# A change to a kernel

A Trainium2 kernel in raw Bass. Each change is traced through the code before it is run; then its result is given, and at the end why.

## The inputs

From the reference program:

~~~python
kernel_name = 'mk_hybrid_d1_jaxref_r8_8fa225'
~~~

The reference program's inputs, by name, type and shape:

~~~text
L0_attn_a_hidden_states: float32 [4, 512, 128]
L0_attn_a_ln1_g: float32 [128]
L0_attn_a_ln1_b: float32 [128]
L0_attn_a_wq: float32 [128, 128]
L0_attn_a_bq: float32 [128]
L0_attn_a_wk: float32 [128, 128]
L0_attn_a_bk: float32 [128]
L0_attn_a_wv: float32 [128, 128]
L0_attn_a_bv: float32 [128]
L0_attn_a_wproj: float32 [128, 128]
L0_attn_a_bproj: float32 [128]
L0_attn_a_ln2_g: float32 [128]
L0_attn_a_ln2_b: float32 [128]
L0_attn_a_w1: float32 [128, 512]
L0_attn_a_b1: float32 [512]
L0_attn_a_w2: float32 [512, 128]
L0_attn_a_b2: float32 [128]
L0_attn_b_Wq: float32 [128, 128]
L0_attn_b_bq: float32 [128]
L0_attn_b_Wk: float32 [128, 128]
L0_attn_b_bk: float32 [128]
L0_attn_b_Wv: float32 [128, 128]
L0_attn_b_bv: float32 [128]
L0_attn_b_Wo: float32 [128, 128]
L0_attn_b_bo: float32 [128]
L0_ffn_W1: float32 [8, 512, 128]
L0_ffn_W2: float32 [8, 128, 512]
L0_ffn_Wr: float32 [8, 128]
~~~

## The kernel

This version passes the check below. Parts that the changes do not touch are left out, as marked.

~~~python
from contextlib import ExitStack
import numpy as np
import concourse.bass as bass
from concourse import mybir
F32 = mybir.dt.float32
BF16 = mybir.dt.bfloat16
ALU = mybir.AluOpType
ACT = mybir.ActivationFunctionType
AXX = mybir.AxisListType.X
P = 128
B, S, D = 4, 512, 128
NT = B * S // P
TB = S // P
EPS = 1e-5
NH, HD, WIN = 16, 8, 64
STEP = WIN // 2
PAD = WIN // 4
SP_ = S + 2 * PAD
HALF = SP_ // 2
NG = 4
PIECES = 4
NPAIR = NH // 2
UNITS = [(k, odd) for k in range(TB) for odd in range(2)]
C0 = [P * k + STEP * odd for k, odd in UNITS]
NU = len(UNITS)
VW = HD + 1
SCALE_A = float(HD) ** -0.5
NW = (S - P) // (P // 2) + 1
SCALE_B = float(1.0 / np.sqrt(8))
NE, DFF = 8, 512
KF = DFF // P
DA = 4 * D
FA = DA // P
COLS = {}
# ... lines 35 to 37 left out
NC_ = sum(w for _, w in COLS.values())
PRIMED = {
# ... lines 40 to 72 left out
class Steps:
    def __init__(self, eng, sem, per, base=0):
        self.eng, self.sem, self.per, self.base, self.n = eng, sem, per, base, 0
    def begin(self, turn):
        self.turn, self.n = turn, 0
    def did(self, ins):
        ins.then_inc(self.sem, 1)
        self.n += 1
    def settle(self):
        self.eng.wait_ge(self.sem, self.turn * self.per + self.base + self.n)
    def end(self):
        assert self.n == self.per, (self.sem, self.n)
def program(nc, a, out):
    ctx = ExitStack()
    with ctx:
        def sb(name, shape, dt=F32):
            return ctx.enter_context(nc.sbuf_tensor(name, shape, dt))
        def sem(name):
            return ctx.enter_context(nc.semaphore(name))
        PS = ctx.enter_context(nc.psum_tensor("PS", [P, 8, 512], F32))
        X = sb("X", [P, NT, D])
        CST = sb("CST", [P, NC_])
        def cst(name):
            o, w = COLS[name]
            return CST[:, o:o + w]
        ident = cst("ident")
        WQ, WK, WV = sb("WQ", [P, D]), sb("WK", [P, D]), sb("WV", [P, D])
        WP, WVP = sb("WP", [64, 2, D]), sb("WVP", [P, D])
        W1A, W2A = sb("W1A", [P, DA]), sb("W2A", [P, FA, D])
        COLA = sb("COLA", [P, 4])
        B1A = sb("B1A", [P, FA])
        ROWS = sb("ROWS", [1, 5, D])
        BVA = sb("BVA", [64, 2])
        WQB, WKB, WVB, WOB = (sb(n, [P, D]) for n in ("WQB", "WKB", "WVB", "WOB"))
        COLB = sb("COLB", [P, 3])
        WRN, WRT = sb("WRN", [NE, D]), sb("WRT", [P, NE])
        W1R, W2R = sb("W1R", [P, NE * KF, D]), sb("W2R", [P, NE, DFF])
        WA = sb("WA", [P, 2, NE, DFF], BF16)
        WB = sb("WB", [P, 2, NE, KF, D], BF16)
        ONES = sb("ONES", [1, P])
# ... lines 113 to 116 left out
        BIASROW = sb("BIASROW", [1, 2, D])
        ST6, T3, MV = sb("ST6", [P, NT, 6]), sb("T3", [P, 4, NT]), sb("MV", [P, NT, 2])
        SM, VE, NHALF = sb("SM", [P, 4, NT]), sb("VE", [P, NT]), sb("NHALF", [P, NT])
        XN, XZ, HZ = (sb(n, [P, TB, D]) for n in ("XN", "XZ", "HZ"))
        XT = sb("XT", [P, SP_])
        QF = sb("QF", [P, 4, HALF])
        HI = sb("HI", [P, 2, HALF], BF16)
        QK = sb("QK", [P, 2, NG, SP_], BF16)
        QKM = sb("QKM", [P, 2, NG, 4, SP_], BF16)
        VB = sb("VB", [P, NU, 2, NPAIR, 2, 2, VW], BF16)
        NM = sb("NM", [P, 2, NH])
        R = sb("R", [P, 2, NH, WIN], BF16)
        PH, PL = sb("PH", [P, 2, NH * WIN], BF16), sb("PL", [P, 2, NH * WIN], BF16)
        PF = sb("PF", [P, 2, NH * WIN])
        DEN = sb("DEN", [P, 2, 2, NPAIR])
        C = sb("C", [P, 2, 2, NPAIR * HD])
        CTE, CTO = sb("CTE", [64, 2, SP_]), sb("CTO", [64, 2, SP_])
        RES2, HT = sb("RES2", [P, TB, D]), sb("HT", [P, S])
        H1 = sb("H1", [P, FA, S])
        FT = QK[:].rearrange("p m g c -> p (m g c)").bitcast(F32)[:, 0:B * S].rearrange("p (c s) -> p c s", s=S)
        FH, FL = (QKM[:, i].rearrange("p g h c -> p (g h c)")[:, 0:NT * P] for i in range(2))
        PR, PRE = sb("PR", [P, NT, NE]), sb("PRE", [P, NT, NE])
        CAND, TOP = (PF[:, i, 0:3 * NT * NE].rearrange("p (r j e) -> p r j e", j=NT, e=NE) for i in range(2))
        REST, SE = sb("REST", [P, NT, NE]), sb("SE", [P, NT, NE])
        GS = sb("GS", [P, 6, NT])
        GATE = sb("GATE", [P, NT, NE])
        XR = [W1R[:, NE * KF - NT + TB * c:NE * KF - NT + TB * c + TB, :] for c in range(B - 1)] + [XZ[:]]
        HF = W1R[:].rearrange("p (c k a) d -> p c k (a d)", c=2, k=KF)
        HH, HL = (W2R[:, 4 * i:4 * i + 4, :].bitcast(BF16).rearrange("p (c a) (g s) -> p c (a g) s", c=2, s=S)
                  for i in range(2))
        XBT, QB, KB, OT = (H1[:, i, :] for i in range(4))
        window = "p (w c) -> p w c"
        VN, PN, PT = (x.rearrange(window, c=P)[:, 0:NW, :] for x in
                      (PH[:].rearrange("p k c -> p (k c)").bitcast(F32), PF[:, 0, :], PF[:, 1, :]))
        BM, BS = sb("BM", [P, 2, NW]), sb("BS", [P, 2, NW])
        s = {n: sem(n) for n in (
            "ld_const", "ld_x", "ld_x_rest", "ld_qk", "ld_attn", "ld_router", "ld_w1", "ld_w2", "ld_rows",
            "pool_consts", "qk_weights", "qkm_zero", "ones_ready", "nhalf_ready", "bias_ps", "bias_ready",
            "bias_row_ps", "bias_row",
            "wt_ps", "wt_hi", "wt_lo", "wr_ps", "wr_ready",
            "a_steps", "p_steps", "h_steps", "h_var", "h_rstd", "a_xz", "a_xt_ps", "a_xt", "a_qk_ps", "a_qf", "a_qk", "a_mask",
            "a_v_ps", "a_vh", "a_vl", "a_s", "a_nm", "a_r", "a_st", "a_ph", "a_pf", "a_pl",
            "a_o", "a_c", "a_ct_ps", "a_ct", "a_proj_ps", "a_pl_pool", "a_res2", "a_hz", "a_ht_ps",
            "a_ht", "a_h_ps", "a_h1", "a_y_ps", "a_x",
            "f_steps", "f_xz", "f_xt_ps", "f_ft", "f_fl", "f_lg_ps", "f_lg", "f_gate", "f_exp", "a_var", "a_rstd", "f_var", "f_rstd", "b_var", "b_rstd",
            "f_z", "f_hf", "f_hh", "f_hl", "f_y", "f_x",
            "b_steps", "b_in_steps", "b_xz", "b_xt_ps", "b_xt", "b_qk_ps", "b_qk", "b_s", "b_m", "b_p", "b_pn",
            "b_pt_ps", "b_pt", "b_v_ps", "b_v", "b_o", "b_ot", "b_y_ps", "b_x",
            "out_done")}
        ctx.enter_context(nc.allow_non_contiguous_dma(reason="small columns of biases"))
        block = ctx.enter_context(nc.Block())
        @block.sync
        def _(sp):
            def load(dst, src, name):
                sp.dma_start(dst, src).then_inc(s[name], 16)
            xv = a["x"].rearrange("b (t p) d -> p (b t) d", p=P)
            col = "(p o) -> p o"
            row = "(o d) -> o d"
            load(X[:, 0:TB, :], xv[:, 0:TB, :], "ld_x")
# ... lines 176 to 200 left out
        LD_QK, LD_ROWS, LD_ATTN = 16 * 6, 16 * 10, 16 * 8
# ... lines 202 to 207 left out
            def rstd(k, name, n, c=TB, o=0):
                pool.wait_ge(s[name + "_var"], n)
                nc.gpsimd.tensor_tensor(SM[:, k, o:o + c], VE[:, o:o + c], NHALF[:, o:o + c], ALU.pow) \
                    .then_inc(s[name + "_rstd"], 1)
# ... lines 212 to 231 left out
            def unit_bias(turn, u):
                buf = u % 2
                pool.wait_ge(s["a_nm"], 1 + turn * 2 * NU + 2 * u + 2)
                if u >= 2:
                    pool.wait_ge(s["a_st"], 1 + turn * 2 * NU + 2 * (u - 1))
                else:
                    pool.wait_ge(s["a_st"], 1 + turn * 2 * NU)
                nc.gpsimd.tensor_tensor(
                    R[:, buf], NM[:, buf].unsqueeze(2).to_broadcast([P, NH, WIN]),
                    I64B[:].unsqueeze(1).to_broadcast([P, NH, WIN]), ALU.mult).then_inc(s["a_r"], 1)
            def probabilities_lo(b, u):
                pool.wait_ge(s["a_pf"], 1 + b * 2 * NU + 2 * u + 2)
                half = slice(512, 1024)
                nc.gpsimd.tensor_tensor(PL[:, u % 2, half], PF[:, u % 2, half], PH[:, u % 2, half], ALU.subtract) \
                    .then_inc(s["a_pl_pool"], 1)
            def units(b, last=False):
                for t in range(NU + 1):
                    if t < NU:
                        unit_bias(b, t)
                    if t:
                        probabilities_lo(b, t - 1)
                    if not last and t == 4:
                        rstd(0, "a", b * 2 + 3)
                    if not last and t == 5:
                        rstd(1, "a", b * 2 + 4)
# ... lines 257 to 269 left out
        FIRST_BANKS = (5, (4, 5) * 8)
        LATER_BANKS = (0, (1, 0) * 2 + (4, 5) * 6)
        EARLY = 4
        XT_BANK = ((4, 5, 4, 6), (6, 4, 5, 6))
        POOL_CONSTS, QK_WEIGHTS = 8, 8
        NWT = 2 * NE
        @block.tensor
        def _(pe):
# ... lines 278 to 280 left out
            def tr(dst, src, n=P):
                return nc.tensor.transpose(dst, src, ident[0:n, 0:n])
            def transpose_weights(i):
                e, second = i % NE, i // NE
                if e == 0:
                    pe.wait_ge(s["ld_w2" if second else "ld_w1"], 16)
                if i >= 4:
                    pe.wait_ge(s["wt_lo"], i - 3)
                for k in range(KF):
                    src = W2R[:, e, k * P:k * P + P] if second else W1R[:, e * KF + k, :]
                    last = tr(PS[:, i % 4, k * P:k * P + P], src)
                last.then_inc(s["wt_ps"], 1)
            def x_t(b, banks):
                pe.wait_ge(s["a_xz"], (b + 1) * TB)
                pe.wait_ge(s["a_nm"], 1 + b * 2 * NU)
                for j in range(TB):
                    last = tr(PS[:, banks[0], j * P:j * P + P], XZ[:, j, :])
                last.then_inc(s["a_xt_ps"], 1)
            def project_qk(b, blocks, banks):
                for n in blocks:
                    if n == 0:
                        pe.wait_ge(s["a_xt"], (b + 1) * 3)
                    if n == EARLY:
                        pe.wait_ge(s["a_c"], 1 + b * 2 * NU)
                    if n >= 2:
                        pe.wait_ge(s["a_qf"], b * 16 + n - 1)
                    m, g, h = n // 8, n // 2 % 4, n % 2
                    mm(PS[:, banks[1][n], 0:HALF], WQK3[:, m, g, :], XT[:, h * HALF:(h + 1) * HALF],
                       start=True, stop=True).then_inc(s["a_qk_ps"], 1)
            def units(b, steps, last=False):
                def scores(u):
                    for k in range(2):
                        pe.wait_ge(s["a_nm"], 1 + b * 2 * NU + max(0, 2 * u + k - 1) if u else b * 2 * NU)
                        for g in (2 * k, 2 * k + 1):
                            for w in range(2):
                                c = C0[u] + WIN * w
                                o = PS[64 * w:64 * w + 64, k, (g % 2) * 256:(g % 2) * 256 + 256]
                                last = mm(o, QK[:, 0, g, c:c + WIN], QKM[:, 1, g, :, c:c + WIN],
                                          start=g % 2 == 0, stop=g % 2 == 1, skip_group_check=True)
                        last.then_inc(s["a_s"], 1)
                def values(u):
                    if u:
                        pe.wait_ge(s["a_vl"], b * 2 * NU + 2 * u)
                    mm(PS[:, 6, 0:D], XT[:, C0[u]:C0[u] + P], WVP[:], start=True, stop=True) \
                        .then_inc(s["a_v_ps"], 1)
                def scores_t(u):
                    pe.wait_ge(s["a_r"], 1 + b * NU + u + 1)
                    for k in range(2):
                        pe.wait_ge(s["a_pf"], 1 + b * 2 * NU + (2 * (u - 1) + k + 1 if u else 0))
                        mm(PS[:, 2 + k, :], WONEB[:], R[:, u % 2, 8 * k:8 * k + 8, :], start=True, stop=False,
                           skip_group_check=True)
# ... lines 332 to 338 left out
                def weighted(u):
# ... lines 340 to 342 left out
                    pe.wait_ge(s["a_vl"], b * 2 * NU + 2 * u + 2)
                    pe.wait_ge(s["a_c"], 1 + b * 2 * NU + (2 * (u - 1) if u >= 2 else 0))
                    n = 4 * VW
                    for p in range(NPAIR):
# ... lines 347 to 353 left out
                def context_t(u):
                    pe.wait_ge(s["a_c"], 1 + b * 2 * NU + 2 * (u + 1))
                    pe.wait_ge(s["a_ct"], 1 + b * 2 * NU + 2 * u)
                    if u == 0:
                        pe.wait_ge(s["a_res2"], 1 + b)
                    tr(PS[:, 7, 0:P], C[:, u % 2].rearrange("q w c -> q (w c)")).then_inc(s["a_ct_ps"], 1)
# ... lines 360 to 376 left out
            def project(b):
                pe.wait_ge(s["a_ct"], 1 + (b + 1) * 2 * NU)
                for j in range(TB):
                    o = PS[:, 6, j * D:j * D + D]
                    mm(o, ONES[:], BIASROW[:, 0, :], start=True, stop=False)
                    for hh in range(2):
                        for ct in (CTE, CTO):
                            last = mm(o, ct[:, hh, PAD + j * P:PAD + j * P + P], WP[:, hh, :], start=False,
                                      stop=hh == 1 and ct is CTO)
                last.then_inc(s["a_proj_ps"], 1)
            def h_t(b):
                pe.wait_ge(s["a_hz"], (b + 1) * TB)
                for j in range(TB):
                    last = tr(PS[:, 7, j * P:j * P + P], HZ[:, j, :])
                last.then_inc(s["a_ht_ps"], 1)
            def hidden_a(b, f):
                if f == 0:
                    pe.wait_ge(s["a_ht"], b + 1)
                mm(PS[:, f, :], W1A[:, f * P:f * P + P], HT[:], start=True, stop=True).then_inc(s["a_h_ps"], 1)
            def output_a(b, tiles):
                pe.wait_ge(s["a_h1"], (b + 1) * FA)
                for j in tiles:
                    o = PS[:, 7, j * D:j * D + D]
                    mm(o, ONES[:], ROWS[:, 3, :], start=True, stop=False)
                    for k in range(FA):
                        last = mm(o, H1[:, k, j * P:j * P + P], W2A[:, k, :], start=False, stop=k == FA - 1)
                if j == TB - 1:
                    last.then_inc(s["a_y_ps"], 1)
            def route_x_t(f, c):
                pe.wait_ge(s["f_xz"], f * NT + (c + 1) * TB)
                if c >= 2:
                    pe.wait_ge(s["f_fl"], f * B + 1)
                for j in range(TB):
                    last = tr(PS[:, XT_BANK[f][c], j * P:j * P + P], XR[c][:, j, :])
                last.then_inc(s["f_xt_ps"], 1)
            def experts(f):
                def hidden(e, c, blocks=range(KF)):
                    i = f * NE * B + e * B + c
                    for k in blocks:
                        if isinstance(e, int) and e == 0 and c == 0:
                            pe.wait_ge(s["f_hh"], 1 + f * NE * B * KF)
                        else:
                            pe.wait_ge(s["f_hh"], 1 + i * KF - KF + k + 1)
                        o = PS[:, k, :]
                        wh, wl = WA[:, 0, e, k * P:k * P + P], WA[:, 1, e, k * P:k * P + P]
                        xh, xl = FH[:, c * S:c * S + S], FL[:, c * S:c * S + S]
                        mm(o, wh, xh, start=True, stop=False)
                        mm(o, wh, xl, start=False, stop=False)
                        mm(o, wl, xh, start=False, stop=True).then_inc(s["f_z"], 1)
                def outputs(e, c):
                    i = f * NE * B + e * B + c
                    pe.wait_ge(s["f_hl"], (i + 1) * KF)
                    pe.wait_ge(s["f_x"], i + 1)
                    for j in range(TB):
                        o = PS[:, 4 + c % 2, j * D:j * D + D]
                        for k in range(KF):
                            hh, hl = HH[:, c % 2, k, j * P:j * P + P], HL[:, c % 2, k, j * P:j * P + P]
                            mm(o, hh, WB[:, 0, e, k, :], start=k == 0, stop=False)
                            mm(o, hh, WB[:, 1, e, k, :], start=False, stop=False)
                            last = mm(o, hl, WB[:, 0, e, k, :], start=False, stop=k == KF - 1)
                    last.then_inc(s["f_y"], 1)
                def logits(c):
                    pe.wait_ge(s["f_ft"], f * B + c + 1)
                    for j in range(TB):
                        t = c * TB + j
                        last = mm(PS[:, 7, t * NE:t * NE + NE], FT[:, c, j * P:j * P + P], WRT[:], start=True,
                                  stop=True)
                    if c == B - 1:
                        last.then_inc(s["f_lg_ps"], 1)
                pe.wait_ge(s["f_fl"], f * B + 1)
                hidden(0, 0)
                if f:
                    route_x_t(f, 2)
                pe.wait_ge(s["f_fl"], f * B + 2)
                pe.wait_ge(s["b_x"], 1 + B) if f else pe.wait_ge(s["a_res2"], 1 + B)
                for k in range(KF):
                    hidden(0, 1, (k,))
                    if k < B - 1:
                        logits(k)
                route_x_t(f, B - 1)
                pe.wait_ge(s["f_fl"], f * B + 3)
                outputs(0, 0)
                logits(B - 1)
                hidden(0, 2)
                pe.wait_ge(s["f_fl"], (f + 1) * B)
                with pe.Fori(0, NE - 1) as e:
                    for c in range(B):
                        outputs(e if c < B - 1 else e + 1, (c + 1) % B)
                        hidden(e if c < B - 3 else e + 1, (c + 3) % B)
                outputs(NE - 1, 1)
                hidden(NE - 1, B - 1)
                for c in range(2, B):
                    outputs(NE - 1, c)
# ... lines 470 to 491 left out
            units(0, (0, 1))
            with pe.Fori(0, B - 1) as b:
                units(b, range(2, NU + 3))
                project_qk(b + 1, (4, 5), LATER_BANKS)
# ... lines 496 to 510 left out
            project(B - 1)
            route_x_t(0, 0)
            h_t(B - 1)
            for f in range(FA):
                hidden_a(B - 1, f)
            route_x_t(0, 1)
            route_x_t(0, 2)
            output_a(B - 1, range(TB))
            experts(0)
            def at(w):
                return w // 4, slice(w % 4 * P, w % 4 * P + P)
            def b_x_t(b):
                pe.wait_ge(s["b_xz"], (b + 1) * TB)
                for j in range(TB):
                    last = tr(PS[:, 6, j * P:j * P + P], XZ[:, j, :])
                last.then_inc(s["b_xt_ps"], 1)
            def b_qk(b):
                pe.wait_ge(s["b_xt"], b + 1)
                pe.wait_ge(s["b_x"], b + 1 if isinstance(b, int) else b)
                mm(PS[:, 7, :], WQB[:], XBT, start=True, stop=True).then_inc(s["b_qk_ps"], 1)
                mm(PS[:, 6, :], WKB[:], XBT, start=True, stop=True).then_inc(s["b_qk_ps"], 1)
            def b_scores(b):
                pe.wait_ge(s["b_qk"], (b + 1) * 2)
                for w in range(NW):
                    c = w * P // 2
                    i, cols = at(w)
                    ins = mm(PS[:, i, cols], QB[:, c:c + P], KB[:, c:c + P], start=True, stop=True)
                    if w in (3, NW - 1):
                        ins.then_inc(s["b_s"], 1)
                for w in range(NW):
                    c = w * P // 2
                    i, cols = at(w)
                    ins = mm(PS[:, 2 + i, cols], XBT[:, c:c + P], WVB[:], start=True, stop=True)
                    if w in (3, NW - 1):
                        ins.then_inc(s["b_v_ps"], 1)
            def b_p_t(b):
                for w in range(NW):
                    i, cols = at(w)
                    if w in (0, 4):
                        pe.wait_ge(s["b_pn"], b * 2 + i + 1)
                    ins = tr(PS[:, i, cols], PN[:, w, :])
                    if w in (3, NW - 1):
                        ins.then_inc(s["b_pt_ps"], 1)
            def b_weighted(b):
                pe.wait_ge(s["b_v"], (b + 1) * 2)
                for w in range(NW):
                    if w in (0, 4):
                        pe.wait_ge(s["b_pt"], b * 2 + w // 4 + 1)
                    c = w // 2 * P
                    last = mm(PS[:, 4 + w % 2, c:c + P], VN[:, w, :], PT[:, w, :], start=True, stop=True)
                last.then_inc(s["b_o"], 1)
            def b_output(b):
                pe.wait_ge(s["b_ot"], b + 1)
                for j in range(TB):
                    o = PS[:, 7, j * D:j * D + D]
                    mm(o, ONES[:], BIASROW[:, 1, :], start=True, stop=False)
                    last = mm(o, OT[:, j * P:j * P + P], WOB[:], start=False, stop=True)
                last.then_inc(s["b_y_ps"], 1)
            pe.wait_ge(s["f_x"], 2 + NE * B)
            b_x_t(0)
            b_qk(0)
            with pe.Fori(0, B - 1) as b:
                b_scores(b)
                b_p_t(b)
                b_x_t(b + 1)
                b_weighted(b)
                b_qk(b + 1)
                pe.wait_ge(s["b_qk"], (b + 1) * 2 + 1)
                b_output(b)
            b_scores(B - 1)
            b_p_t(B - 1)
            route_x_t(1, 0)
            b_weighted(B - 1)
            b_output(B - 1)
            route_x_t(1, 1)
            experts(1)
        @block.scalar
        def _(act):
            fn = nc.scalar.activation
            for name in PRIMED["scalar"]:
                act.sem_inc(s[name], 1)
            act.wait_ge(s["ld_qk"], LD_QK)
            for dst, src, name in ((W1R, a["W1"].rearrange("e (k p) d -> p (e k) d", p=P), "ld_w1"),
                                   (W2R, a["W2"].rearrange("e d f -> d e f"), "ld_w2"), (WRN, a["Wr"], "ld_router")):
                act.dma_start(dst[:], src).then_inc(s[name], 16)
            def weights_hi(i):
                e, second = i % NE, i // NE
                act.wait_ge(s["wt_ps"], i + 1)
                o = WB[:, 0, e].rearrange("p k d -> p (k d)") if second else WA[:, 0, e, :]
                fn(o, PS[:, i % 4, :], ACT.Copy).then_inc(s["wt_hi"], 1)
            def x_t(b, banks):
                act.wait_ge(s["a_xt_ps"], b + 1)
                for dst, src, w in ((PAD, 0, S), (0, 0, PAD), (PAD + S, S - PAD, PAD)):
                    fn(XT[:, dst:dst + w], PS[:, banks[0], src:src + w], ACT.Identity, scale=COLA[:, 0:1],
                       bias=COLA[:, 1:2]).then_inc(s["a_xt"], 1)
            def qk_out(b, blocks, banks):
                for n in blocks:
                    m, g = n // 8, n // 2 % 4
                    act.wait_ge(s["a_qk_ps"], b * 16 + n + 1)
                    act.wait_ge(s["a_qk"], 1 + b * 16 + (n - 3 if n >= 4 else 0))
                    fn(QF[:, n % 4, :], PS[:, banks[1][n], 0:HALF], ACT.Identity,
                       scale=SCALE_A if m == 0 else 1.0, bias=BQK3[:, m, g:g + 1]).then_inc(s["a_qf"], 1)
            def units(b, steps, last=False):
                def values_hi(u):
                    act.wait_ge(s["a_v_ps"], b * NU + u + 1)
                    for w in range(2):
                        rows = slice(64 * w, 64 * w + 64)
                        fn(VB[rows, u, 0, :, :, w, 0:HD].rearrange("q p h d -> q (p h) d"),
                           PS[rows, 6, 0:D].rearrange("q (c d) -> q c d", d=HD), ACT.Copy,
                           scale=cst("valid")[rows, u:u + 1]).then_inc(s["a_vh"], 1)
                def exponentials(u):
                    buf = u % 2
                    act.wait_ge(s["a_o"], 1 + b * NU + (u - 1 if u >= 2 else 0))
                    for k in range(2):
                        act.wait_ge(s["a_st"], 1 + b * 2 * NU + 2 * u + k + 1)
                        half = slice(512 * k, 512 * k + 512)
                        fn(PH[:, buf, half], PS[:, 2 + k, :], ACT.Exp).then_inc(s["a_ph"], 1)
                        fn(PF[:, buf, half], PS[:, 2 + k, :], ACT.Exp).then_inc(s["a_pf"], 1)
                def context_out(u):
                    k, odd = UNITS[u]
                    act.wait_ge(s["a_ct_ps"], 1 + b * NU + u + 1)
                    for w in range(2):
                        c = C0[u] + WIN * w
                        fn((CTO if odd else CTE)[:, :, c:c + WIN],
                           PS[64 * w:64 * w + 64, 7, 0:P].rearrange("c (h q) -> c h q", h=2), ACT.Copy) \
                            .then_inc(s["a_ct"], 1)
# ... lines 637 to 650 left out
            def h_t(b):
                act.wait_ge(s["a_ht_ps"], b + 1)
                fn(HT[:], PS[:, 7, :], ACT.Identity, scale=COLA[:, 2:3], bias=COLA[:, 3:4]).then_inc(s["a_ht"], 1)
            def gelu(b, k):
                act.wait_ge(s["a_h_ps"], b * FA + k + 1)
                fn(H1[:, k, :], PS[:, k, :], ACT.Gelu, bias=B1A[:, k:k + 1]).then_inc(s["a_h1"], 1)
            def route_x_t(f, c):
                act.wait_ge(s["f_xt_ps"], f * B + c + 1)
                fn(FH[:, c * S:c * S + S], PS[:, XT_BANK[f][c], :], ACT.Copy)
                fn(FT[:, c, :], PS[:, XT_BANK[f][c], :], ACT.Copy).then_inc(s["f_ft"], 1)
# ... lines 661 to 671 left out
            units(0, (0, 1))
            with act.Fori(0, B - 1) as b:
                units(b, range(2, NU + 3))
                qk_out(b + 1, range(4, 7), LATER_BANKS)
# ... lines 676 to 681 left out
            units(B - 1, range(2, NU + 3), last=True)
            route_x_t(0, 0)
            h_t(B - 1)
            for k in range(FA):
                gelu(B - 1, k)
            route_x_t(0, 1)
            route_x_t(0, 2)
            def experts(f):
                def silu(e, c, blocks=range(KF)):
                    i = f * NE * B + e * B + c
                    for k in blocks:
                        act.wait_ge(s["f_z"], i * KF + k + 1)
                        if isinstance(e, int) and e == 0 and c < 2:
                            act.wait_ge(s["f_y"], f * NE * B)
                        else:
                            act.wait_ge(s["f_y"], i - 1)
                        fn(HF[:, c % 2, k, :], PS[:, k, :], ACT.Silu).then_inc(s["f_hf"], 1)
                        fn(HH[:, c % 2, k, :], PS[:, k, :], ACT.Silu).then_inc(s["f_hh"], 1)
                silu(0, 0)
                if f:
                    route_x_t(f, 2)
                silu(0, 1, (0, 1))
                route_x_t(f, B - 1)
                silu(0, 1, (2, 3))
                act.wait_ge(s["f_lg"], f + 1)
                fn(PRE[:], PR[:], ACT.Exp).then_inc(s["f_exp"], 1)
                with act.Fori(0, NE - 1) as e:
                    for c in range(B):
                        silu(e if c < B - 2 else e + 1, (c + 2) % B)
                for c in range(2):
                    silu(NE - 1, c + 2)
            experts(0)
            def b_x_t(b):
                act.wait_ge(s["b_xt_ps"], b + 1)
                fn(XBT, PS[:, 6, :], ACT.Copy).then_inc(s["b_xt"], 1)
            def b_qk(b):
                for m, (dst, bank) in enumerate(((QB, 7), (KB, 6))):
                    act.wait_ge(s["b_qk_ps"], b * 2 + m + 1)
                    fn(dst, PS[:, bank, :], ACT.Identity, bias=COLB[:, m:m + 1]).then_inc(s["b_qk"], 1)
            halves = (slice(0, 4), slice(4, NW))
            def copy_windows(dst, bank, ws, name):
                n = P * (ws.stop - ws.start)
                fn(dst[:, ws, :], PS[:, bank, 0:n].rearrange("p (w c) -> p w c", c=P), ACT.Copy).then_inc(s[name], 1)
            def b_softmax(b):
                act.wait_ge(s["b_m"], b + 1)
                for w in range(NW):
                    cols = slice(w % 4 * P, w % 4 * P + P)
                    fn(PN[:, w, :], PS[:, w // 4, cols], ACT.Exp, scale=SCALE_B, bias=BM[:, 1, w:w + 1],
                       accum_out=BS[:, 0, w:w + 1]).then_inc(s["b_p"], 1)
                for i, ws in enumerate(halves):
                    act.wait_ge(s["b_v_ps"], b * 2 + i + 1)
                    copy_windows(VN, 2 + i, ws, "b_v")
            def b_p_t(b):
                for i, ws in enumerate(halves):
                    act.wait_ge(s["b_pt_ps"], b * 2 + i + 1)
                    copy_windows(PT, i, ws, "b_pt")
            b_x_t(0)
            b_qk(0)
            with act.Fori(0, B - 1) as b:
                b_softmax(b)
                b_p_t(b)
                b_x_t(b + 1)
                b_qk(b + 1)
            b_softmax(B - 1)
            b_p_t(B - 1)
            route_x_t(1, 0)
            route_x_t(1, 1)
            experts(1)
        @block.vector
        def _(dve):
            v = nc.vector
            for name in PRIMED["vector"]:
                dve.sem_inc(s[name], 1)
            dve.sem_inc(s["f_x"], 2)
            def weights_lo(i):
                e, second = i % NE, i // NE
                dve.wait_ge(s["wt_hi"], i + 1)
                hi, lo = (WB[:, c, e].rearrange("p k d -> p (k d)") if second else WA[:, c, e, :] for c in range(2))
                v.tensor_tensor(lo, PS[:, i % 4, :], hi, ALU.subtract).then_inc(s["wt_lo"], 1)
            def variance(st, tile, var, c=TB, o=0):
                at = slice(o, o + c)
                for j in range(c):
                    st.did(v.bn_stats(ST6[:, o + j, :], tile(j)))
                st.settle()
                st.did(v.tensor_tensor(T3[:, 0, at], ST6[:, at, 1], ST6[:, at, 4], ALU.add))
                st.did(v.tensor_tensor(T3[:, 1, at], ST6[:, at, 1], ST6[:, at, 4], ALU.subtract))
                st.did(v.tensor_tensor(T3[:, 2, at], ST6[:, at, 2], ST6[:, at, 5], ALU.add))
                st.settle()
                st.did(v.tensor_scalar(MV[:, at, 0], T3[:, 0, at], 0.5, None, ALU.mult))
                st.did(v.scalar_tensor_tensor(T3[:, 3, at], T3[:, 1, at], 0.25, T3[:, 1, at], ALU.mult, ALU.mult))
                st.settle()
                st.did(v.scalar_tensor_tensor(MV[:, at, 1], T3[:, 2, at], 1.0 / D, T3[:, 3, at], ALU.mult, ALU.add))
                st.settle()
                v.tensor_scalar(VE[:, at], MV[:, at, 1], EPS, None, ALU.add).then_inc(s[var], 1)
            def stats(st, tile, var, n, c=TB):
                variance(st, tile, var, c)
                dve.wait_ge(s[var.replace("var", "rstd")], n)
            def normalise(dst, tile, r, name, c=TB, o=0):
                for j in range(c):
                    v.tensor_scalar(dst[:, j, :], tile(j), MV[:, o + j, 0:1], SM[:, r, o + j:o + j + 1],
                                    ALU.subtract, ALU.mult).then_inc(s[name], 1)
            ps = Steps(dve, s["p_steps"], TB + 6 + 3 + TB + 16)
            st = Steps(dve, s["a_steps"], 3 * NU)
            hs = Steps(dve, s["h_steps"], 1 + TB + 6)
            def input_variance(b):
                ps.begin(b)
                variance(ps, lambda j: X[:, TB * b + j, :], "a_var")
            def input_second_variance(b):
                dve.wait_ge(s["a_rstd"], b * 2 + 1)
                ps.did(v.tensor_tensor(SM[:, 1, 0:TB], MV[:, 0:TB, 1], SM[:, 0, 0:TB], ALU.mult))
                ps.settle()
                ps.did(v.tensor_tensor(SM[:, 2, 0:TB], SM[:, 1, 0:TB], SM[:, 0, 0:TB], ALU.mult))
                ps.settle()
                v.tensor_scalar(VE[:, 0:TB], SM[:, 2, 0:TB], EPS, None, ALU.add).then_inc(s["a_var"], 1)
            def input_normalised(b):
                dve.wait_ge(s["a_rstd"], b * 2 + 2)
                ps.did(v.tensor_tensor(SM[:, 3, 0:TB], SM[:, 1, 0:TB], SM[:, 0, 0:TB], ALU.mult))
                ps.settle()
                normalise(XZ, lambda j: X[:, TB * b + j, :], 3, "a_xz")
            def input_once_normalised(b):
                for j in range(TB):
                    ps.did(v.tensor_scalar(XN[:, j, :], X[:, TB * b + j, :], MV[:, j, 0:1], SM[:, 0, j:j + 1],
                                           ALU.subtract, ALU.mult))
            def split_qk(b, n):
                m, g, h = n // 8, n // 2 % 4, n % 2
                cols = slice(h * HALF, (h + 1) * HALF)
                dve.wait_ge(s["a_qf"], b * 16 + n + 1)
                ps.did(v.tensor_copy(HI[:, n % 2, :], QF[:, n % 4, :]))
                ps.settle()
                v.scalar_tensor_tensor(QK[:, m, g, cols], HI[:, n % 2, :], cst("mk" if m else "mq"),
                                       QF[:, n % 4, :], ALU.mult, ALU.add).then_inc(s["a_qk"], 1)
            def one_head(b, m):
                dve.wait_ge(s["a_qk"], 1 + b * 16 + 8 * (m + 1))
                for i in range(4):
                    rows = slice(32 * i, 32 * i + 32)
                    v.tensor_copy(QKM[rows, m, :, i, :], QK[rows, m, :, :]).then_inc(s["a_mask"], 1)
            def units(b, steps, last=False):
                def maxima(u):
                    for k in range(2):
                        dve.wait_ge(s["a_s"], b * 2 * NU + 2 * u + k + 1)
                        dve.wait_ge(s["a_r"], 1 + b * NU + (u - 1 if u >= 2 else 0))
                        v.tensor_reduce(NM[:, u % 2, 8 * k:8 * k + 8],
                                        PS[:, k, :].rearrange("q (h c) -> q h c", c=WIN), op=ALU.max, axis=AXX,
                                        negate=True).then_inc(s["a_nm"], 1)
                def values_lo(u):
                    dve.wait_ge(s["a_vh"], b * 2 * NU + 2 * u + 2)
                    for w in range(2):
                        rows = slice(64 * w, 64 * w + 64)
                        hi, lo = (VB[rows, u, i, :, :, w, 0:HD].rearrange("q p h d -> q (p h) d") for i in range(2))
                        v.scalar_tensor_tensor(lo, PS[rows, 6, 0:D].rearrange("q (c d) -> q c d", d=HD),
                                               cst("valid")[rows, u:u + 1], hi, ALU.mult, ALU.subtract) \
                            .then_inc(s["a_vl"], 1)
                def probabilities_lo(u):
                    half = slice(0, 512)
                    dve.wait_ge(s["a_pf"], 1 + b * 2 * NU + 2 * u + 1)
                    v.tensor_tensor(PL[:, u % 2, half], PF[:, u % 2, half], PH[:, u % 2, half], ALU.subtract) \
                        .then_inc(s["a_pl"], 1)
                def normalised(u):
                    buf = u % 2
                    dve.wait_ge(s["a_o"], 1 + b * NU + u + 1)
                    dve.wait_ge(s["a_ct_ps"], 1 + b * NU + (u - 1 if u >= 2 else 0))
                    def o(hh):
                        return PS[64 * hh:64 * hh + 64, 4 + buf, 0:4 * VW * NPAIR].rearrange(
                            "q (p h w v) -> q h w p v", p=NPAIR, h=2, w=2)[:, hh]
# ... lines 846 to 876 left out
            def residual(b):
                dve.wait_ge(s["a_proj_ps"], 1 + b + 1)
                hs.begin(b)
                hs.did(v.tensor_tensor(RES2[:], PS[:, 6, :].rearrange("p (j d) -> p j d", d=D), XN[:], ALU.add))
                hs.settle()
                variance(hs, res, "h_var", o=TB)
                hs.end()
            def residual_normalised(b):
                dve.wait_ge(s["h_rstd"], b + 1)
                normalise(HZ, res, 0, "a_hz", o=TB)
            def output_a(b):
                dve.wait_ge(s["a_y_ps"], b + 1)
                xs = X[:, bass.ds(TB * b, TB), :]
                v.tensor_tensor(RES2[:], PS[:, 7, :].rearrange("p (j d) -> p j d", d=D), RES2[:], ALU.add) \
                    .then_inc(s["a_res2"], 1)
                dve.wait_ge(s["a_res2"], 1 + b + 1)
                v.tensor_tensor(xs, xs, RES2[:], ALU.add).then_inc(s["a_x"], 1)
            fs = Steps(dve, s["f_steps"], B * (TB + 6) + 14)
            def route_variance(f, c):
                if c == 0:
                    fs.begin(f)
                variance(fs, lambda j: X[:, TB * c + j, :], "f_var", o=TB * c)
            def route_normalised(f, c):
                dve.wait_ge(s["f_rstd"], f * B + c + 1)
                normalise(XR[c], lambda j: X[:, TB * c + j, :], 0, "f_xz", o=TB * c)
            def route_x_lo(f, c):
                dve.wait_ge(s["f_ft"], f * B + c + 1)
                cols = slice(S * c, S * c + S)
                v.tensor_tensor(FL[:, cols], PS[:, XT_BANK[f][c], :], FH[:, cols], ALU.subtract) \
                    .then_inc(s["f_fl"], 1)
# ... lines 907 to 964 left out
            def experts(f):
                def gates():
# ... lines 967 to 975 left out
                    def lowest(r, ks):
                        fs.settle()
                        fs.did(v.tensor_reduce(GS[:, ks, :], CAND[:, r], op=ALU.max, axis=AXX))
                        fs.settle()
                        fs.did(v.tensor_tensor(TOP[:, r], CAND[:, r], over(ks), ALU.is_equal))
                        fs.settle()
                    fs.did(v.scalar_tensor_tensor(CAND[:, 0], PR[:], 0.0, order, ALU.is_equal, ALU.mult))
                    lowest(0, 1)
                    fs.did(v.scalar_tensor_tensor(REST[:], TOP[:, 0], -3.0e38, PR[:], ALU.mult, ALU.add))
                    fs.settle()
                    fs.did(v.tensor_reduce(GS[:, 2, :], REST[:], op=ALU.max, axis=AXX))
                    fs.settle()
                    fs.did(v.tensor_tensor(SE[:], REST[:], over(2), ALU.is_equal))
                    fs.settle()
                    fs.did(v.tensor_tensor(CAND[:, 1], SE[:], order, ALU.mult))
                    lowest(1, 3)
                    fs.did(v.tensor_tensor(TOP[:, 2], TOP[:, 0], TOP[:, 1], ALU.add))
                    fs.settle()
                    dve.wait_ge(s["f_exp"], f + 1)
                    fs.did(v.tensor_tensor(SE[:], TOP[:, 2], PRE[:], ALU.mult))
                    fs.settle()
                    fs.did(v.tensor_reduce(GS[:, 4, :], SE[:], op=ALU.add, axis=AXX))
                    fs.settle()
                    fs.did(v.reciprocal(GS[:, 5, :], GS[:, 4, :]))
                    fs.settle()
                    v.tensor_tensor(GATE[:], SE[:], over(5), ALU.mult) \
                        .then_inc(s["f_gate"], 1)
                    fs.end()
                def hidden_lo(e, c, blocks=range(KF)):
                    i = f * NE * B + e * B + c
                    for k in blocks:
                        dve.wait_ge(s["f_hh"], 1 + i * KF + k + 1)
                        v.tensor_tensor(HL[:, c % 2, k, :], HF[:, c % 2, k, :], HH[:, c % 2, k, :], ALU.subtract) \
                            .then_inc(s["f_hl"], 1)
                def combine(e, c):
                    i = f * NE * B + e * B + c
                    dve.wait_ge(s["f_y"], i + 1)
                    for j in range(TB):
                        t = c * TB + j
                        last = v.scalar_tensor_tensor(X[:, t, :], PS[:, 4 + c % 2, j * D:j * D + D], GATE[:, t, gate_col(e)],
                                                      X[:, t, :], ALU.mult, ALU.add)
                    last.then_inc(s["f_x"], 1)
                def gate_col(e):
                    return bass.ds(e, 1)
                route_variance(f, B - 1)
                if f:
                    route_x_lo(f, 1)
                else:
                    hidden_lo(0, 0, (0, 1))
                route_normalised(f, B - 1)
                hidden_lo(0, 0, range(KF) if f else (2, 3))
                if f:
                    route_x_lo(f, 2)
# ... lines 1029 to 1032 left out
                dve.wait_ge(s["f_gate"], f + 1)
                with dve.Fori(0, NE - 1) as e:
                    for c in range(B):
                        combine(e, c)
                        hidden_lo(e if c < B - 2 else e + 1, (c + 2) % B)
                for c in range(B):
                    combine(NE - 1, c)
                    if c < B - 2:
                        hidden_lo(NE - 1, c + 2)
                dve.wait_ge(s["f_x"], 2 + NE * B * (f + 1))
            experts(0)
            bi = Steps(dve, s["b_in_steps"], TB + 6)
            bs = Steps(dve, s["b_steps"], 2 + 2 + 1)
            def b_variance(b):
                bi.begin(b)
                variance(bi, lambda j: X[:, TB * b + j, :], "b_var")
                bi.end()
            def b_normalised(b):
                dve.wait_ge(s["b_rstd"], b + 1)
                normalise(XZ, lambda j: X[:, TB * b + j, :], 0, "b_xz")
            halves = (slice(0, 4), slice(4, NW))
            def b_max(b):
                bs.begin(b)
                for i, ws in enumerate(halves):
                    dve.wait_ge(s["b_s"], b * 2 + i + 1)
                    n = P * (ws.stop - ws.start)
                    bs.did(v.tensor_reduce(BM[:, 0, ws], PS[:, i, 0:n].rearrange("p (w c) -> p w c", c=P), op=ALU.max,
                                           axis=AXX, negate=True))
                bs.settle()
                v.tensor_scalar(BM[:, 1, :], BM[:, 0, :], SCALE_B, None, ALU.mult).then_inc(s["b_m"], 1)
            def b_divide(b):
                dve.wait_ge(s["b_p"], (b + 1) * NW)
                bs.did(v.reciprocal(BS[:, 1, :], BS[:, 0, :]))
                bs.settle()
                bs.did(v.tensor_tensor(BS[:, 1, :], BS[:, 1, :], cst("cnt"), ALU.mult))
                bs.settle()
                for ws in halves:
                    n = ws.stop - ws.start
                    v.tensor_tensor(PN[:, ws, :], PN[:, ws, :], BS[:, 1, ws].unsqueeze(2).to_broadcast([P, n, P]),
                                    ALU.mult).then_inc(s["b_pn"], 1)
            def b_context(b):
                dve.wait_ge(s["b_o"], b + 1)
                bs.did(v.tensor_copy(OT, PS[:, 4, :]))
                bs.settle()
                mid = slice(P // 2, S - P // 2)
                v.tensor_tensor(OT[:, mid], OT[:, mid], PS[:, 5, 0:S - P], ALU.add).then_inc(s["b_ot"], 1)
                bs.end()
            def b_output(b):
                dve.wait_ge(s["b_y_ps"], b + 1)
                xs = X[:, bass.ds(TB * b, TB), :]
                v.tensor_tensor(xs, PS[:, 7, :].rearrange("p (j d) -> p j d", d=D), xs, ALU.add).then_inc(s["b_x"], 1)
            b_variance(0)
            b_normalised(0)
            with dve.Fori(0, B - 1) as b:
                b_max(b)
                b_variance(b + 1)
                b_divide(b)
                b_normalised(b + 1)
                b_context(b)
                b_output(b)
            dve.wait_ge(s["b_x"], B)
            route_variance(1, 0)
            b_max(B - 1)
            route_normalised(1, 0)
            route_variance(1, 1)
            b_divide(B - 1)
            route_normalised(1, 1)
            route_variance(1, 2)
            b_context(B - 1)
            route_normalised(1, 2)
            route_x_lo(1, 0)
            b_output(B - 1)
            dve.wait_ge(s["b_x"], 1 + B)
            experts(1)
PREFIX = {"a": "L0_attn_a_", "b": "L0_attn_b_", "f": "L0_ffn_"}
INPUTS = [("x", "L0_attn_a_hidden_states")] \
# ... lines 1109 to 1112 left out
def kernel(**inputs):
    import concourse.bacc as bacc
    from concourse.bass_utils import run_bass_kernel_spmd
    nc = bacc.Bacc("TRN2", target_bir_lowering=False, num_devices=1)
    arrays, args = {}, {}
    for name, given in INPUTS:
        arr = np.ascontiguousarray(inputs[given])
        arrays["in_" + name] = arr
        args[name] = nc.dram_tensor("in_" + name, arr.shape, F32, kind="ExternalInput").ap()
    arrays["in_cst"] = constants()
    args["cst"] = nc.dram_tensor("in_cst", (P, NC_), F32, kind="ExternalInput").ap()
    out = nc.dram_tensor("out", (B, S, D), F32, kind="ExternalOutput").ap()
# ... lines 1125 to 1128 left out
~~~

## The check

Each version is built for the chip and then run in the instruction-level simulator with its race detector on. The run must end, and the outputs must be finite and agree with the reference within bounds. A version can fail by a data race, a semaphore race, a deadlock, NaN or inf, wrong values, a read of memory that it has not written, or a refusal by the build. The simulator fills memory that was never written with NaN and refuses most reads of bytes that still belong to an earlier tile.

## Change 1, to the kernel above

~~~diff
--- before.py
+++ after.py
@@ -526,7 +526,6 @@
                 last.then_inc(s["b_xt_ps"], 1)
             def b_qk(b):
                 pe.wait_ge(s["b_xt"], b + 1)
-                pe.wait_ge(s["b_x"], b + 1 if isinstance(b, int) else b)
                 mm(PS[:, 7, :], WQB[:], XBT, start=True, stop=True).then_inc(s["b_qk_ps"], 1)
                 mm(PS[:, 6, :], WKB[:], XBT, start=True, stop=True).then_inc(s["b_qk_ps"], 1)
             def b_scores(b):
@@ -537,6 +536,7 @@
                     ins = mm(PS[:, i, cols], QB[:, c:c + P], KB[:, c:c + P], start=True, stop=True)
                     if w in (3, NW - 1):
                         ins.then_inc(s["b_s"], 1)
+            def b_values(b):
                 for w in range(NW):
                     c = w * P // 2
                     i, cols = at(w)
@@ -569,17 +569,19 @@
             pe.wait_ge(s["f_x"], 2 + NE * B)
             b_x_t(0)
             b_qk(0)
+            b_scores(0)
+            b_values(0)
             with pe.Fori(0, B - 1) as b:
-                b_scores(b)
+                b_x_t(b + 1)
+                pe.wait_ge(s["b_x"], 1 + b)
+                b_qk(b + 1)
                 b_p_t(b)
-                b_x_t(b + 1)
                 b_weighted(b)
-                b_qk(b + 1)
-                pe.wait_ge(s["b_qk"], (b + 1) * 2 + 1)
+                b_scores(b + 1)
                 b_output(b)
-            b_scores(B - 1)
+                b_values(b + 1)
+            route_x_t(1, 0)
             b_p_t(B - 1)
-            route_x_t(1, 0)
             b_weighted(B - 1)
             b_output(B - 1)
             route_x_t(1, 1)
@@ -728,6 +730,7 @@
                     cols = slice(w % 4 * P, w % 4 * P + P)
                     fn(PN[:, w, :], PS[:, w // 4, cols], ACT.Exp, scale=SCALE_B, bias=BM[:, 1, w:w + 1],
                        accum_out=BS[:, 0, w:w + 1]).then_inc(s["b_p"], 1)
+            def b_values(b):
                 for i, ws in enumerate(halves):
                     act.wait_ge(s["b_v_ps"], b * 2 + i + 1)
                     copy_windows(VN, 2 + i, ws, "b_v")
@@ -739,10 +742,12 @@
             b_qk(0)
             with act.Fori(0, B - 1) as b:
                 b_softmax(b)
+                b_x_t(b + 1)
+                b_values(b)
+                b_qk(b + 1)
                 b_p_t(b)
-                b_x_t(b + 1)
-                b_qk(b + 1)
             b_softmax(B - 1)
+            b_values(B - 1)
             b_p_t(B - 1)
             route_x_t(1, 0)
             route_x_t(1, 1)
@@ -1083,16 +1088,20 @@
                 v.tensor_tensor(xs, PS[:, 7, :].rearrange("p (j d) -> p j d", d=D), xs, ALU.add).then_inc(s["b_x"], 1)
             b_variance(0)
             b_normalised(0)
-            with dve.Fori(0, B - 1) as b:
-                b_max(b)
-                b_variance(b + 1)
+            b_variance(1)
+            b_max(0)
+            def b_turn(b, ahead):
+                b_normalised(b + 1)
                 b_divide(b)
-                b_normalised(b + 1)
+                ahead()
                 b_context(b)
+                b_max(b + 1)
                 b_output(b)
+            with dve.Fori(0, B - 2) as b:
+                b_turn(b, lambda: b_variance(b + 2))
+            dve.wait_ge(s["b_x"], 1 + B - 2)
+            b_turn(B - 2, lambda: route_variance(1, 0))
             dve.wait_ge(s["b_x"], B)
-            route_variance(1, 0)
-            b_max(B - 1)
             route_normalised(1, 0)
             route_variance(1, 1)
             b_divide(B - 1)
~~~

### Trace

1. The diff, hunk by hunk.
- PE `b_qk`: the `b_x` wait leaves the function.
- PE `b_scores` is split: the value products (banks 2, 3, `b_v_ps`) become `b_values`.
- PE driver: `b_scores(0)`, `b_values(0)` peeled; each trip runs `b_x_t(b+1)`, `wait b_x 1+b`, `b_qk(b+1)`, `b_p_t(b)`, `b_weighted(b)`, `b_scores(b+1)`, `b_output(b)`, `b_values(b+1)`. `wait b_qk (b+1)*2+1` is removed and `route_x_t(1, 0)` (bank 6) moves ahead of `b_p_t(3)`.
- ACT: the VN copies become `b_values`; a trip is softmax, x_t, values, qk, p_t.
- DVE: `b_variance(1)`, `b_max(0)` peeled; `b_turn` runs normalised(b+1), divide(b), ahead, context(b), max(b+1), output(b). The loop is `Fori(0, 2)`, then `wait b_x 3` and `b_turn(2, route_variance(1, 0))`.

2. Bank 7 without the wait inside `b_qk`. `b_x` is primed by 1, since the passing code waits for `1 + B` after four outputs. At trip b, `pe.wait_ge(s["b_x"], 1 + b)` means outputs 0..b-1 have been read from bank 7. For b_qk(0) nothing in this phase has used the bank. The removed `b_qk` wait guarded `b_output(b)` overwriting Q(b+1) in bank 7; `b_scores(b+1)` now waits `b_qk >= (b+2)*2` earlier on PE, which is stronger. Closed.

3. Banks 0 and 1. `b_scores(b+1)` overwrites the transposes that ACT copies into PT. `b_weighted(b)` waits `b_pt` for `b*2+1` and `b*2+2` first, so both copies are finished. Banks 2 and 3: `b_values(b+1)` follows `b_weighted(b)`, which waits `b_v >= (b+1)*2`. Bank 6: `b_x_t(b+1)` follows `b_scores(b)`, which waits for both ACT reads of Q and K. All close.

4. SBUF tiles across PE and ACT. XBT is rewritten after `b_xt_ps` reaches b+2, and that transpose follows `b_values(b)` on PE; the Trainium skill's TensorE page says MATMULs complete in program order. VN is rewritten after `b_v_ps` of trip b, which follows `b_weighted(b-1)`. PN is rewritten by softmax(b+1), after ACT has waited `b_pt_ps` of trip b. These hold.

5. XZ, MV, SM. Does `b_normalised(b+1)` overwrite XZ while `b_x_t(b)` reads it? `b_max(b)` precedes it and waits `b_s`, and scores(b) follow that transpose and the `b_qk` wait. `b_variance(1)` directly after `b_normalised(0)` writes MV only past a `settle` on four later bn_stats on the same FIFO engine. Pool rewrites SM only after the corresponding `b_var`. Some pool lines are left out; those shown raise no conflict.

6. Cross-engine cycle? For trip 1: DVE `b_max(1)` in turn 0 needs scores(1), which needs ACT qk(1), which precedes p_t(0) on ACT. PE issues qk(1), p_t(0), weighted(0), scores(1), output(0), and DVE runs context(0), max(1), output(0). The orders agree, so these waits form no cycle.

7. Route part. `route_variance(1, 0)` reads X tiles 0..3, final after output(0); `wait b_x 3` covers outputs 0 and 1. `route_x_t(1, 0)` writes bank 6 after scores(3) has waited for ACT's K read. `route_normalised(1, 0)` precedes `b_divide(3)` on DVE, so PE's earlier `f_xz` wait can be met.

8. The `Steps` counters. `bs = Steps(dve, s["b_steps"], 2 + 2 + 1)`, and `settle` waits for `self.turn * self.per + self.base + self.n`. Only `b_max` calls `bs.begin(b)`. Before the change, `b_max(b)` stood at the head of the body, so `turn` was the loop variable for divide and context. Now `b_max(0)` outside sets `turn = 0`, and the body's divide and context come before `b_max(b + 1)`. Are their thresholds still per trip?

9. A `Fori` body is emitted once from Python. When `b_divide(b)` is emitted, `bs.turn` is the integer 0 and `bs.n` is 2. The reciprocal makes n 3, so the emitted wait is `b_steps >= 3`; after the multiply it is `>= 4`; in `b_context` it is `>= 5`. None depends on b. The `end` assertion sees n = 5 and passes, so nothing in Python stops this.

10. Trip b=0: `b_max(0)` gives 2, reciprocal 3, multiply 4, copy 5. The waits are exact. `b_max(1)` then begins turn b+1, waits for `(b+1)*5+2 = 7`, and reaches it.

11. Trip b=1: `b_steps` is already 7. `bs.did(v.reciprocal(BS[:, 1, :], BS[:, 0, :]))` would raise it to 8, but the following wait asks for 3 and passes at once. `v.tensor_tensor(BS[:, 1, :], BS[:, 1, :], cst("cnt"), ALU.mult)` reads BS[:, 1] with nothing ordering it after the reciprocal. The wait for 4 also passes, so the PN multiply reads BS[:, 1] unordered. In `b_context(1)` the wait for 5 passes before the OT copy has landed, and the in-place add reads OT[:, mid].

12. Could FIFO issue or the pipeline flush close it? The Trainium skill's VectorE page says the DRAIN does not make a same-engine read-after-write safe and that AWS's compiler treats one as needing a semaphore. No other wait stands between the reciprocal and the multiply. The hazard stays open.

13. After the loop, `b_turn(2, ...)` starts with `bs.turn` equal to the expression `b + 1` over a finished loop's variable. If it held 2, the threshold would be 18 against a reachable 13, a hang; if it held 1, the threshold would be right. The printed lines do not settle this, nor whether the build accepts it. Either way trip 1 executes earlier.

14. Weighing. Banks, tile reuse and the cross-engine order hold. The certain fault is the stale turn in trip b=1: same-engine read-after-write on BS, then on OT, with waits already satisfied. A possible hang from the escaped loop variable comes later. The forecast is a data race on BS[:, 1] in the second DVE trip.

Verdict before the run: it fails with a data race (chance of passing: 4 in 100).

### Result

The version failed with a data race.

~~~text
RaceCondition: Single-core race (core 0)
READ(BS) without proper synchronization with prior op WRITE(BS) which is DVE instruction #1065, but this READ is only synchronized with DVE instructions through #1059.
Prior Instruction I-5569 : DVE Reciprocal wait:S[b_p]>=R[DVE_tmp_5566] out=[dt.float32@BS_set+7:[[14, 128], [1, 7]]] in=[dt.float32@BS_set:[[14, 128], [1, 7]]]  update:S[b_steps]++1
Current Instruction I-5571 : DVE TensorTensor wait:S[b_steps]>=3 out=[dt.float32@BS_set+7:[[14, 128], [1, 7]]] in=[dt.float32@BS_set+7:[[14, 128], [1, 7]], dt.float32@CST_set+362:[[377, 128], [1, 7]]] op=AluOpType.mult  update:S[b_steps]++1
~~~

## Trying a fix

Steps 9 and 11 found this fault. The Reciprocal I-5569 writes BS, and the TensorTensor I-5571 reads it behind `S[b_steps]>=3`. That 3 is turn 0 frozen into the body; trip b=1 needs 8. `b_divide(b)` must state its own turn, which also serves `b_context(b)` and `b_turn(B - 2, ...)`.

~~~diff
--- before.py
+++ after.py
@@ -1068,4 +1068,5 @@
             def b_divide(b):
                 dve.wait_ge(s["b_p"], (b + 1) * NW)
+                bs.turn = b
                 bs.did(v.reciprocal(BS[:, 1, :], BS[:, 0, :]))
                 bs.settle()
~~~

The waits become b*5+3, b*5+4 and b*5+5, and `b_max(b + 1)` still waits for (b+1)*5+2. The count n stays 2 on entry to `b_divide`, so `end` sees 5. In `b_turn(B - 2, ...)` the turn is the integer 2, so its first wait is 13, which is reached, and no loop variable escapes. Bank, tile and engine orders recounted from the printed lines hold. The remaining risk is a second fault involving the left-out Pool lines. Chance of passing: 88 in 100.

The patched version passed the check.

The run confirms that per-trip thresholds remove the reported race and that nothing it hid fails the check; the patched version was not run on a chip. It does not test the OT wait alone. The patch cures the fault and takes back no part of the change: it adds no wait, only corrects what existing ones ask for. `bs.turn = b` at the head of `b_turn` would serve too.

## Why change 1 failed

The deciding rule is on the Trainium skill's VectorE page: the DRAIN does not make a same-engine read-after-write safe, and stale reads were measured on trn2. A chip is therefore exposed too; this kernel was not run on one. Before the change, `b_max(b)` headed the loop body and called `bs.begin(b)` with the loop variable, so every later `settle` in that trip asked for a count of its own turn.

The trace in hindsight. Steps 9 to 11 decided it, and step 12 rightly refused queue order as protection. The later races of step 11, on BS as the PN multiply reads it and on OT, are likely by the same arithmetic but not named by the message. The possible hang of step 13 stays unsettled for the failing version, because the race was reported first. The patched version does not have it: `b_turn(B - 2, ...)` now passes the integer 2 to `b_divide`, which sets the turn from it. Step 5 rested partly on left-out Pool lines; the pass of the patched version agrees with it.

To carry over. When a software-pipelining change peels or rotates the stage that calls `begin` on a step counter, recompute every later `settle` threshold for the second trip of the hardware loop, since a turn set before the loop is frozen into the body as a constant.
